# A change to a kernel

A Trainium2 kernel in raw Bass. Each change is traced through the code before it is run; then its result is given, and at the end why.

## The inputs

From the reference program:

~~~python
kernel_name = 'mk_dlrm_tower_d1_rec_r8_6b499e'
~~~

The reference program's inputs, by name, type and shape:

~~~text
dense_ctx: float32 [512, 16]
ids: int32 [512, 64]
tbl_0: float32 [1250, 16]
tbl_1: float32 [125000, 16]
tbl_2: float32 [1250, 16]
tbl_3: float32 [1000, 16]
tbl_4: float32 [125000, 16]
tbl_5: float32 [1000, 16]
tbl_6: float32 [12500, 16]
tbl_7: float32 [12500, 16]
tbl_8: float32 [125000, 16]
tbl_9: float32 [125000, 16]
tbl_10: float32 [12500, 16]
tbl_11: float32 [125000, 16]
tbl_12: float32 [1250, 16]
tbl_13: float32 [12500, 16]
tbl_14: float32 [1000, 16]
tbl_15: float32 [125000, 16]
tbl_16: float32 [12500, 16]
tbl_17: float32 [1000, 16]
tbl_18: float32 [1000, 16]
tbl_19: float32 [1000, 16]
tbl_20: float32 [12500, 16]
tbl_21: float32 [125000, 16]
tbl_22: float32 [1000, 16]
tbl_23: float32 [125000, 16]
tbl_24: float32 [125000, 16]
tbl_25: float32 [125000, 16]
tbl_26: float32 [12500, 16]
tbl_27: float32 [125000, 16]
tbl_28: float32 [1250, 16]
tbl_29: float32 [1000, 16]
tbl_30: float32 [1000, 16]
tbl_31: float32 [1000, 16]
tbl_32: float32 [125000, 16]
tbl_33: float32 [12500, 16]
tbl_34: float32 [12500, 16]
tbl_35: float32 [1250, 16]
tbl_36: float32 [12500, 16]
tbl_37: float32 [125000, 16]
tbl_38: float32 [1000, 16]
tbl_39: float32 [12500, 16]
tbl_40: float32 [125000, 16]
tbl_41: float32 [12500, 16]
tbl_42: float32 [12500, 16]
tbl_43: float32 [12500, 16]
tbl_44: float32 [12500, 16]
tbl_45: float32 [1250, 16]
tbl_46: float32 [1000, 16]
tbl_47: float32 [1000, 16]
tbl_48: float32 [1250, 16]
tbl_49: float32 [1000, 16]
tbl_50: float32 [1000, 16]
tbl_51: float32 [1250, 16]
tbl_52: float32 [1250, 16]
tbl_53: float32 [1250, 16]
tbl_54: float32 [1000, 16]
tbl_55: float32 [1000, 16]
tbl_56: float32 [1000, 16]
tbl_57: float32 [1000, 16]
tbl_58: float32 [1000, 16]
tbl_59: float32 [1000, 16]
tbl_60: float32 [1000, 16]
tbl_61: float32 [1000, 16]
tbl_62: float32 [1000, 16]
tbl_63: float32 [1000, 16]
W_top1: float32 [400, 512]
b_top1: float32 [512]
W_top2: float32 [512, 256]
b_top2: float32 [256]
W_top3: float32 [256, 1]
L0_rec_W0: float32 [128, 4096]
L0_rec_b0: float32 [128]
L0_rec_W1: float32 [128, 8192]
L0_rec_b1: float32 [128]
L0_rec_W2: float32 [128, 8192]
L0_rec_b2: float32 [128]
~~~

## The kernel

This version passes the check below. Lines that stand in the diff are not repeated here, as marked.

~~~python
import concourse.bass as bass
from concourse import mybir
from contextlib import ExitStack
F32 = mybir.dt.float32
F32R = mybir.dt.float32r
I32 = mybir.dt.int32
ALU = mybir.AluOpType
ACT = mybir.ActivationFunctionType
AX_X = mybir.AxisListType.X
P = 128
BATCH, FIELDS, DIM, DENSE = 512, 64, 16, 16
H = 128
TOP1, TOP2 = 512, 256
CB = 32
NC = CB * DIM
NCHUNK = BATCH // CB
GC = 4
NG = NCHUNK // GC
GB = GC * CB
SHIFTS = FIELDS // 2 + 1
T0 = (SHIFTS + 1) // 2
QT = 2
ITEMS = 1 + (T0 - 1) // QT
ZRING = 3
GPQ = P // DIM
NQ = NC // P
UF = NC // H
BATCHES = NQ * FIELDS // UF // 4
UNITS = 4 * BATCHES
PERQ = BATCHES // NQ
STEPS = {"fold0": (0, 0), "fold1": (1, 1), "add1": (2, 1), "add2": (3, 3), "add3": (4, 4)}
FOLDS = 2
LAST_BLOCK = len(STEPS) * NQ * NCHUNK - FOLDS
W2P = 16
W2F = FIELDS // W2P
W2RING = 4
W1P = 8
GATHERS = CB // 2
ITEM_AFTER = {1: 0, 6: 1, 11: 2, 16: 3, 22: 4, 29: 5, 37: 6, 44: 7, 51: 8}
G_AFTER = {20: 0, 25: 1, 30: 2, 34: 3}
X0T_AFTER = 29
W2_AFTER = [40 + 3 * p // 2 for p in range(W2P)]
MAKE_ITEM_AFTER = {1: 3, 2: 4, 4: 5, 5: 6, 7: 7, 9: 8, 11: 0, 12: 1, 14: 2}
MAKE_BD_AFTER = {1: (0,), 3: (1,), 5: (2,), 6: (3,)}
COPY_G_AFTER = {5: 0, 6: 1, 7: 2, 8: 3}
COPY_X0T_AFTER = 7
# ... lines 47 to 52 stand in the diff
    return GC * per_chunk * g + (per_chunk * c + more)
def steps_before(g, c, q, name, done=False):
    place = STEPS[name][0] + (1 if done else 0)
    if isinstance(g, int) and GC * g + c == 0 and q == 0:
        return {"add1": 0, "add2": 1, "add3": 2}[name] + (1 if done else 0)
    return at(g, c, NQ * len(STEPS), len(STEPS) * q + place - FOLDS)
def cin_tower(nc, ids, table, dense_t, consts, params, b1_row, w0a, w0b, w1, w2, wt1, wt2, out):
    ctx = ExitStack()
    with ctx:
        def sb(name, shape, dt=F32):
            return ctx.enter_context(nc.sbuf_tensor(name, shape, dt))
        def pb(name, shape):
            return ctx.enter_context(nc.psum_tensor(name, shape, F32))
        def sem(name):
            return ctx.enter_context(nc.semaphore(name))
        x0_dram = nc.dram_tensor("x0_scratch", (GC, 2 * FIELDS, NC), F32, kind="Internal").ap()
        const_sb = sb("const_sb", [P, GPQ + P + 2])
        mask = const_sb[:, 0:GPQ]
        ident = const_sb[:, GPQ:GPQ + P]
        vmax = const_sb[:, GPQ + P:GPQ + P + 1]
        voff = const_sb[:, GPQ + P + 1:GPQ + P + 2]
        rows_sb = sb("rows_sb", [P, NCHUNK * GATHERS], I32)
        rows_chunk = sb("rows_chunk", [P, GC, GATHERS], I32)
        carrier = sb("carrier", [P, 1])
        xg = sb("xg", [P, GC, GATHERS * DIM])
        w0_sb = sb("w0_sb", [P, T0, H])
        w1h = sb("w1h", [P, FIELDS, H], F32R)
        w1l = sb("w1l", [P, FIELDS, H], F32R)
        w2_sb = sb("w2_sb", [P, W2RING, W2F, H])
        xi = sb("xi", [P, 2, NC])
        xs = sb("xs", [P, ZRING, QT, NC])
        z = sb("z", [P, ZRING, QT, NC])
        x1h = sb("x1h", [P, 2, NC], F32R)
        x1l = sb("x1l", [P, 2, NC], F32R)
        x0t_sb = sb("x0t_sb", [P, 2, 2, P])
        batch_sb = sb("batch_sb", [P, PERQ, 3, NC])
        acc = sb("acc", [P, 3, NC])
        part = sb("part", [P, H])
        x2t = sb("x2t", [P, 2, NQ, H])
        b1_sb = sb("b1_sb", [P, H])
        x0bd = sb("x0bd", [P, 2, GPQ, FIELDS])
        g_sb = sb("g_sb", [P, FIELDS, GB])
        sums = sb("sums", [P, 3, BATCH])
        M1, M2 = TOP1 // P, TOP2 // P
        params_sb = sb("params_sb", [P, 3 + M1 + 2 * M2])
        bias = params_sb[:, 0:3]
        bt_sb = params_sb[:, 3:3 + M1 + M2]
        wt3_sb = params_sb[:, 3 + M1 + M2:3 + M1 + 2 * M2]
        bias_sums = sb("bias_sums", [P, 3])
        ids_sb = acc[:, 0, 0:NCHUNK * GATHERS].bitcast(I32)
        w1_raw = g_sb
        w0b_sb = batch_sb[:].rearrange("p a b n -> p (a b n)")[:, 0:(T0 - 1) * H]\
            .rearrange("p (t o) -> p t o", o=H)
        flat = xs[:].rearrange("p a b n -> p (a b n)")
        wt1_sb = flat[:, 0:3 * TOP1].rearrange("p (k m) -> p k m", m=TOP1)
        wt2_sb = flat[:, 3 * TOP1:3 * TOP1 + M1 * TOP2].rearrange("p (k m) -> p k m", m=TOP2)
        dense_sb = flat[0:DENSE, 3 * TOP1 + M1 * TOP2:3 * TOP1 + M1 * TOP2 + BATCH]
        wt1d_sb = xi[0:DENSE, 0, :]
        zflat = z[:].rearrange("p a b n -> p (a b) n")
        h1_sb = zflat[:, 0:M1, :]
        h2_sb = zflat[:, M1:M1 + M2, :]
        y_sb = acc[0:1, 0, :]
        w2_rest = batch_sb[:].rearrange("p a b n -> p (a b n)")[:, 0:(W2P - W2RING) * W2F * H]\
            .rearrange("p (f o) -> p f o", o=H)
        acc0 = pb("acc0", [P, NC])
        y_act_ps = [pb(f"y_act_ps_{i}", [P, NC]) for i in range(3)]
        y_dve_ps = [pb(f"y_dve_ps_{i}", [P, NC]) for i in range(2)]
        small_ps = pb("small_ps", [P, 512])
        x0t_ps = small_ps[:, 0:2 * P]
        s2_ps = small_ps[:, 2 * P:2 * P + CB]
        g_ps = pb("g_ps", [P, GPQ * FIELDS])
        g_last_ps = [g_ps, acc0]
        h1_ps = y_act_ps + y_dve_ps[0:1]
        h2_ps = [y_dve_ps[1], acc0]
        y_ps = g_ps[0:1, :]
        x3_ps = small_ps[:, 3 * P:3 * P + GB]
        const_loaded = sem("const_loaded")
        ids_loaded = sem("ids_loaded")
        params_loaded = sem("params_loaded")
        b1_loaded = sem("b1_loaded")
        w2_rest_loaded = [sem(f"w2_rest_loaded_{i}") for i in range(W2P // W2RING - 1)]
# ... lines 134 to 140 stand in the diff
        w1_loaded = [sem(f"w1_loaded_{i}") for i in range(2)]
        w1h_ready = sem("w1h_ready")
        w1l_ready = sem("w1l_ready")
        w2_loaded = [sem(f"w2_loaded_{i}") for i in range(W2RING)]
        bias_sums_ready = sem("bias_sums_ready")
        xi_loaded = [sem(f"xi_loaded_{i}") for i in range(2)]
        xs_loaded = [sem(f"xs_loaded_{i}") for i in range(ZRING)]
        z_ready = sem("z_ready")
        z_used = sem("z_used")
        x1_ready = sem("x1_ready")
        x1_split = sem("x1_split")
        x1_summed = sem("x1_summed")
        x1_sums_ready = sem("x1_sums_ready")
        x0t_done = sem("x0t_done")
        x0t_ready = sem("x0t_ready")
        y_done = sem("y_done")
        y_act = sem("y_act")
        y_dve = sem("y_dve")
        x2_step = sem("x2_step")
        x0bd_ready = sem("x0bd_ready")
        s2_done = sem("s2_done")
        s2_ready = sem("s2_ready")
        g_done = sem("g_done")
        g_ready = sem("g_ready")
        w2_used = sem("w2_used")
        x3_ready = sem("x3_ready")
        top_loaded = sem("top_loaded")
        h_done = sem("h_done")
        h_ready = sem("h_ready")
        y_stored = sem("y_stored")
        block = ctx.enter_context(nc.Block())
        def run_chunks(eng, chunk):
            chunk(0, 0, 0)
            with eng.Fori(0, NG - 1) as g:
                for c in range(1, GC + 1):
                    chunk(g, c, None)
# ... lines 177 to 184 stand in the diff
            sp.dma_start(w0_sb[:], w0a).then_inc(w0_loaded, 16)
            sp.dma_start(w0b_sb, w0b).then_inc(w0b_loaded, 16)
            for half in range(2):
                h = FIELDS // 2
                sp.dma_start(w1_raw[:, half * h:(half + 1) * h, :], w1[:, half * h:(half + 1) * h, :])\
# ... lines 190 to 199 stand in the diff
                for s2 in range(2):
                    sp.dma_start(xi[s2 * FIELDS:(s2 + 1) * FIELDS, par, :],
                                 x0_dram[s, 0:FIELDS, :]).then_inc(xi_loaded[par], 16)
            def load_xs(s, r):
                tiles = item_tiles(r)
                for s2 in range(1 if r == 0 else 2):
                    first = s2 + 2 * tiles[0]
                    src = x0_dram[s, first:first + FIELDS, :]
# ... lines 208 to 224 stand in the diff
                if k != NCHUNK - 1:
                    load_chunk(g, c + 1, range(ZRING, ITEMS))
                if not (k is not None and k + 2 >= NCHUNK):
# ... lines 228 to 234 stand in the diff
            sp.dma_start(dense_sb, dense_t).then_inc(top_loaded, 16)
            sp.wait_ge(h_ready, M1 + M2 + 1)
            sp.dma_start(out.rearrange("b a -> a b"), y_sb).then_inc(y_stored, 16)
            sp.wait_ge(y_stored, 16)
# ... lines 239 to 245 stand in the diff
                nc.gpsimd.tensor_tensor(carrier[:], vmax, voff, ALU.add)
                for j in range(GATHERS):
# ... lines 248 to 260 stand in the diff
            act.dma_start(const_sb[:], consts).then_inc(const_loaded, 16)
            act.dma_start(params_sb[:], params).then_inc(params_loaded, 16)
            def load_w2(p):
                act.dma_start(w2_sb[:, p % W2RING, :, :], w2[:, p * W2F:(p + 1) * W2F, :])\
                    .then_inc(w2_loaded[p % W2RING], 16)
            act.wait_ge(params_loaded, 16)
            nc.scalar.mul(bias_sums[:], bias, float(DIM)).then_inc(bias_sums_ready, 1)
            for p in range(W1P):
                fs = slice(p * FIELDS // W1P, (p + 1) * FIELDS // W1P)
                act.wait_ge(w1_loaded[2 * p // W1P], 16)
                nc.scalar.activation(w1h[:, fs, :], w1_raw[:, fs, :], ACT.Copy).then_inc(w1h_ready, 1)
            def copy_x0t(par, done):
                act.wait_ge(x0t_done, done)
# ... lines 274 to 284 stand in the diff
                b = (c - 1) % GC * CB + q * GPQ
                nc.scalar.activation(g_sb[:, :, b:b + GPQ].rearrange("p f b -> p b f"),
                                     bank[:].rearrange("p (b f) -> p b f", f=FIELDS),
                                     ACT.Copy).then_inc(g_ready, 1)
            def copy_s2(g, c):
                act.wait_ge(s2_done, at(g, c, 1, 0))
                nc.scalar.activation(sums[:, 1, bass.ds(at(g, c, CB, -CB), CB)], s2_ps, ACT.Copy)\
                    .then_inc(s2_ready, 1)
            def copy_x3(g):
                act.wait_ge(w2_used, W2P * g + W2P)
                nc.scalar.activation(sums[:, 2, bass.ds(GB * g, GB)], x3_ps, ACT.Identity,
# ... lines 296 to 304 stand in the diff
                        act.wait_ge(x2_step, steps_before(g, c - 1, NQ - 1, f"add{max(b, 1)}", done=True))
                    for i in range(3):
                        act.wait_ge(y_done, at(g, c, UNITS, 4 * j + i + 1))
                        for n in range(UF):
                            f = UF * (4 * b + i) + n
                            last = nc.scalar.activation(batch_sb[:, b, i, n * H:(n + 1) * H],
                                                        y_act_ps[i][:, n * H:(n + 1) * H], ACT.Copy,
                                                        scale=scale_of(par, q, f))
                        last.then_inc(y_act, 1)
                        for p in range(W2P - W2RING):
                            if c == GC and (W2_AFTER[p] + 1, W2_AFTER[p] + 2)[W2_AFTER[p] % 4 == 2] == 4 * j + i:
                                act.wait_ge(w2_used, W2P * g + p + 1)
                                load_w2(p + W2RING)
                    if k != 0 and j in COPY_G_AFTER:
                        if COPY_G_AFTER[j] == 0:
                            copy_s2(g, c)
                        copy_g(g, c, COPY_G_AFTER[j])
                    if k != NCHUNK - 1 and j == COPY_X0T_AFTER:
# ... lines 323 to 328 stand in the diff
                        for p in range(W2RING):
                            load_w2(p)
                    if c == GC and j == X3_AFTER:
                        copy_x3(g)
            run_chunks(act, chunk)
            act.wait_ge(x2_step, LAST_BLOCK)
            for i in range(1, W2P // W2RING):
                n = W2RING * W2F
                act.dma_start(w2_rest[:, (i - 1) * n:i * n, :], w2[:, i * n:(i + 1) * n, :])\
                    .then_inc(w2_rest_loaded[i - 1], 16)
            copy_s2(NG - 1, GC)
            for q in range(NQ):
                copy_g(NG - 1, GC, q)
            copy_x3(NG - 1)
            for m in range(M1):
                act.wait_ge(h_done, m + 1)
                nc.scalar.activation(h1_sb[:, m, :], h1_ps[m][:], ACT.Relu, bias=bt_sb[:, m:m + 1])\
                    .then_inc(h_ready, 1)
            for m in range(M2):
                act.wait_ge(h_done, M1 + m + 1)
                nc.scalar.activation(h2_sb[:, m, :], h2_ps[m][:], ACT.Relu, bias=bt_sb[:, M1 + m:M1 + m + 1])\
                    .then_inc(h_ready, 1)
            act.wait_ge(h_done, M1 + M2 + 1)
            nc.scalar.activation(y_sb, y_ps, ACT.Copy).then_inc(h_ready, 1)
        @block.vector
        def _(dve):
            dve.wait_ge(ids_loaded, 16)
            dve.wait_ge(const_loaded, 16)
# ... lines 357 to 397 stand in the diff
                first = isinstance(g, int) and GC * g + c == 0 and q == 0
                if not (first and name == "add1"):
                    dve.wait_ge(x2_step, steps_before(g, c, q, name) - (0 if first else place - needs))
            def fold0():
                nc.vector.tensor_reduce(part[:], acc[:].rearrange("p s (f o) -> p o (s f)", o=H), AX_X, ALU.add)\
                    .then_inc(x2_step, 1)
            def fold1(par, q):
                nc.vector.tensor_tensor(x2t[:, par, q, :], part[:], b1_sb[:], ALU.add).then_inc(x2_step, 1)
            def make_bd(g, c, q):
                par = (c - 1) % 2
                if q >= 2 or isinstance(g, int) and GC * g + c == NCHUNK:
                    dve.wait_ge(g_done, at(g, c, NQ, q - 1 - NQ))
                col = q // 2 * FIELDS
                nc.vector.tensor_tensor(
                    x0bd[:, q % 2, :, :],
                    x0t_sb[:, par, q % 2, col:col + FIELDS].unsqueeze(1).to_broadcast([P, GPQ, FIELDS]),
# ... lines 414 to 422 stand in the diff
                        f = UF * (4 * b + 3) + n
                        slot = batch_sb[:, b, 0, n * H:(n + 1) * H]
                        last = nc.vector.scalar_tensor_tensor(
                            out=slot, in0=y_dve_ps[j % 2][:, n * H:(n + 1) * H], scalar=scale_of(par, q, f),
                            in1=slot, op0=ALU.mult, op1=ALU.add)
                    last.then_inc(y_dve, 1)
                    folds = k != 0 or q > 0
                    if folds and b == 0:
                        wait_step(g, c, q, "fold0")
                        fold0()
# ... lines 433 to 443 stand in the diff
                        wait_step(g, c, q, f"add{b}")
                        nc.vector.tensor_tensor(acc[:], batch_sb[:, 0, :, :] if b == 1 else acc[:],
                                                batch_sb[:, b, :, :], ALU.add).then_inc(x2_step, 1)
                    if k != 0:
                        for e in MAKE_BD_AFTER.get(j, ()):
# ... lines 449 to 454 stand in the diff
                        dve.wait_ge(x1_summed, NCHUNK)
                        dve.wait_ge(bias_sums_ready, 1)
                        nc.vector.tensor_scalar(sums[:, 0, :], sums[:, 0, :], bias_sums[:, 0:1], None, ALU.add)\
                            .then_inc(x1_sums_ready, 1)
            run_chunks(dve, chunk)
            dve.wait_ge(x2_step, LAST_BLOCK)
            fold0()
            dve.wait_ge(x2_step, LAST_BLOCK + 1)
            fold1((NCHUNK - 1) % 2, NQ - 1)
            for q in range(2, NQ):
                make_bd(NG - 1, GC, q)
        @block.tensor
# ... lines 467 to 490 stand in the diff
                bank = g_last_ps[q % 2] if last else g_ps
                if q == 0:
                    pe.wait_ge(x2_step, LAST_BLOCK + FOLDS if last else steps_before(g, c, 0, "fold1", done=True))
                    for e in range(NQ):
                        mm = nc.tensor.matmul(s2_ps[:, e * GPQ:(e + 1) * GPQ], x2t[:, par, e, :], mask,
                                              start=True, stop=True)
                    mm.then_inc(s2_done, 1)
                elif not (last and q == 1):
                    pe.wait_ge(g_ready, at(g, c, NQ, q - NQ - (1 if last else 0)))
                pe.wait_ge(x0bd_ready, at(g, c, NQ, q + 1 - NQ))
                nc.tensor.matmul(bank[:], x2t[:, par, q, :], x0bd[:, q % 2, :, :].rearrange("p b f -> p (b f)"),
                                 start=True, stop=True).then_inc(g_done, 1)
            def use_w2(g, p):
                if p == 0:
                    pe.wait_ge(g_ready, NQ * GC * g + NQ * GC)
                rest = isinstance(g, int) and p >= W2RING
                if not rest:
                    pe.wait_ge(w2_loaded[p % W2RING], 16 * (W2P // W2RING) * g + 16 * (p // W2RING + 1))
                elif p % W2RING == 0:
                    pe.wait_ge(w2_rest_loaded[p // W2RING - 1], 16)
                for n in range(W2F):
                    f = p * W2F + n
                    w = w2_rest[:, f - W2RING * W2F, :] if rest else w2_sb[:, p % W2RING, n, :]
                    mm = nc.tensor.matmul(x3_ps, w, g_sb[:, f, :],
                                          start=(f == 0), stop=(f == FIELDS - 1))
# ... lines 516 to 523 stand in the diff
                        y_ps = y_act_ps[bank]
                        if not (k == 0 and j == 0):
                            pe.wait_ge(y_act, at(g, c, 3 * BATCHES, 3 * (j - 1) + bank + 1))
                    else:
                        y_ps = y_dve_ps[j % 2]
                        if not (k == 0 and j < 2):
                            pe.wait_ge(y_dve, at(g, c, BATCHES, j - 1))
                    cols = slice(q * P, (q + 1) * P)
                    nc.tensor.matmul(y_ps[:], x1h[:, par, cols], w1h[:, fs, :].rearrange("h f o -> h (f o)"),
                                     start=True, stop=False)
                    nc.tensor.matmul(y_ps[:], x1h[:, par, cols], w1l[:, fs, :].rearrange("h f o -> h (f o)"),
# ... lines 535 to 544 stand in the diff
                        transpose_x0((c + 1) % GC, g + (c + 1) // GC + 1)
                    if c == GC and u in W2_AFTER:
                        use_w2(g, W2_AFTER.index(u))
            run_chunks(pe, chunk)
            def top1(m, n):
                mm = nc.tensor.matmul(h1_ps[m][:], wt1_sb[:, n, m * P:(m + 1) * P], sums[:, n, :],
                                      start=False, stop=(n == 2))
                if n == 2:
                    mm.then_inc(h_done, 1)
            pe.wait_ge(top_loaded, 64)
            pe.wait_ge(x1_sums_ready, 1)
            for m in range(M1):
                if m < M1 - 1:
                    pe.wait_ge(y_act, 3 * BATCHES * NCHUNK - 2 + m)
                else:
                    pe.wait_ge(y_dve, BATCHES * NCHUNK - 1)
                nc.tensor.matmul(h1_ps[m][:], wt1d_sb[:, m * P:(m + 1) * P], dense_sb, start=True, stop=False)
                top1(m, 0)
            for q in range(NQ):
                make_g(NG - 1, GC, q)
                if q > 0:
                    pe.wait_ge(s2_ready, NCHUNK)
                    top1(q - 1, 1)
            top1(M1 - 1, 1)
            for p in range(W2P):
                use_w2(NG - 1, p)
            pe.wait_ge(x3_ready, NG)
            for m in range(M1):
                top1(m, 2)
            pe.wait_ge(y_dve, BATCHES * NCHUNK)
            for n in range(M1):
                pe.wait_ge(h_ready, n + 1)
                for m in range(M2):
                    mm = nc.tensor.matmul(h2_ps[m][:], wt2_sb[:, n, m * P:(m + 1) * P], h1_sb[:, n, :],
                                          start=(n == 0), stop=(n == M1 - 1))
                    if n == M1 - 1:
                        mm.then_inc(h_done, 1)
            for m in range(M2):
                pe.wait_ge(h_ready, M1 + m + 1)
                mm = nc.tensor.matmul(y_ps, wt3_sb[:, m:m + 1], h2_sb[:, m, :], start=(m == 0), stop=(m == M2 - 1))
            mm.then_inc(h_done, 1)
def kernel(**inputs):
    import numpy as _np
    import concourse.bacc as _bacc
    from concourse import mybir as _mybir
# ... lines 590 to 596 stand in the diff
    first = _np.tile(_np.arange(FIELDS), 2 * T0)
    second = (first + _np.repeat(_np.arange(2 * T0), FIELDS)) % FIELDS
    w0a = w0[:, first, second].reshape(H, T0, P).transpose(2, 1, 0)
    w0b = w0[:, second, first].reshape(H, T0, P).transpose(2, 1, 0)[:, :T0 - 1]
    consts = _np.zeros((P, GPQ + P + 2), _np.float32)
    consts[_np.arange(P), _np.arange(P) // DIM] = 1.0
    consts[_np.arange(P), GPQ + _np.arange(P)] = 1.0
    starts = [sum(sizes[:f]) for f in range(FIELDS)]
    consts[:, GPQ + P] = _np.tile([n - 1 for n in sizes], 2)
    consts[:, GPQ + P + 1] = _np.tile(starts, 2)
# ... lines 607 to 613 stand in the diff
        "params": _np.concatenate([column(inputs[n]) for n in (
            "L0_rec_b0", "L0_rec_b1", "L0_rec_b2", "b_top1", "b_top2", "W_top3")], axis=1),
        "b1_row": _np.asarray(inputs["L0_rec_b1"]).reshape(1, H),
        "w0a": w0a, "w0b": w0b,
        "w1": w1.transpose(1, 2, 0),
        "w2": w2.transpose(1, 2, 0), "wt1": inputs["W_top1"], "wt2": inputs["W_top2"],
    }
    nc = _bacc.Bacc("TRN2", target_bir_lowering=False, num_devices=1)
    arrays, args = {}, []
    for name, a in laid.items():
        a = _np.ascontiguousarray(a)
        arrays[f"in_{name}"] = a
        args.append(nc.dram_tensor(f"in_{name}", a.shape, _mybir.dt.from_np(a.dtype), kind="ExternalInput").ap())
    args.append(nc.dram_tensor("out_y", (BATCH, 1), _mybir.dt.float32, kind="ExternalOutput").ap())
    cin_tower(nc, *args)
    r = _run(nc, [arrays], core_ids=[0])
    return r.results[0]["out_y"]
~~~

## The check

Each version is built for the chip and then run in the instruction-level simulator with its race detector on. The run must end, and the outputs must be finite and agree with the reference within bounds. A version can fail by a data race, a semaphore race, a deadlock, NaN or inf, wrong values, a read of memory that it has not written, or a refusal by the build. The simulator fills memory that was never written with NaN and refuses most reads of bytes that still belong to an earlier tile.

## Change 1, to the kernel above

~~~diff
--- before.py
+++ after.py
@@ -47,6 +47,19 @@
 X1_AFTER = 12
 SPLIT_X1_AFTER = 13
 X3_AFTER = 15
+HALF = NC // 2
+HALF_GATHERS = GATHERS // 2
+HALF_ITEMS = 5
+EXTRA = 2 * HALF_ITEMS - ITEMS
+HALF_RING = [(k + 2) % ZRING for k in range(2 * HALF_ITEMS)]
+FIRST_HALF_AFTER = {3: 5, 7: 6, 11: 7, 15: 8, 19: 9}
+FIRST_ITEM_AFTER = {28: 0, 31: 1, 34: 2, 37: 3, 40: 4, 42: 5, 45: 6, 48: 7, 51: 8}
+FIRST_MAKE_HALF_AFTER = {0: 8, 1: 9}
+FIRST_MAKE_ITEM_AFTER = {3: 0, 4: 1, 5: 2, 6: 3, 7: 4, 8: 5, 9: 6, 10: 7, 11: 8, 12: 9, 13: 10, 14: 11}
+HALF_X1_AFTER = 5
+def half_tiles(k):
+    r = k % HALF_ITEMS
+    return [T0 - 1] if r == 0 else list(range(2 * QT * (r - 1), 2 * QT * r))
 def item_tiles(r):
     return [T0 - 1] if r == 0 else list(range(QT * (r - 1), QT * r))
 def at(g, c, per_chunk, more):
@@ -134,7 +147,13 @@
         rows_ready = sem("rows_ready")
         rows_copied = sem("rows_copied")
         gathered = [sem(f"gathered_{i}") for i in range(GC)]
+        gathered_first = sem("gathered_first")
         x0_stored = [sem(f"x0_stored_{i}") for i in range(GC)]
+        xi_first_loaded = sem("xi_first_loaded")
+        x1_first_ready = sem("x1_first_ready")
+        x1_first_split = sem("x1_first_split")
+        x0t_first_done = sem("x0t_first_done")
+        x0t_first_ready = sem("x0t_first_ready")
         w0_loaded = sem("w0_loaded")
         w0b_loaded = sem("w0b_loaded")
         w0_ready = sem("w0_ready")
@@ -177,8 +196,12 @@
             for c in range(1, GC):
                 chunk(NG - 1, c, GC * (NG - 1) + c)
         def scale_of(par, q, f):
-            col = (q // 2) * FIELDS + f
-            return x0t_sb[:, par, q % 2, col:col + 1]
+            col = (q % 2) * FIELDS + f
+            return x0t_sb[:, par, q // 2, col:col + 1]
+        xs_half = xs[:].rearrange("p a b n -> p a (b n)").rearrange("p a (t n) -> p a t n", n=HALF)
+        z_half = z[:].rearrange("p a b n -> p a (b n)").rearrange("p a (t n) -> p a t n", n=HALF)
+        def slot_gathers(s, uses):
+            return 16 * GATHERS * uses - (16 * HALF_GATHERS if s == 0 else 0)
         @block.sync
         def _(sp):
             sp.dma_start(ids_sb, ids).then_inc(ids_loaded, 16)
@@ -190,10 +213,14 @@
                     .then_inc(w1_loaded[half], 16)
             sp.dma_start(b1_sb[:], b1_row.to_broadcast([P, H])).then_inc(b1_loaded, 16)
             def store_x0(uses, s):
-                sp.wait_ge(gathered[s], 16 * GATHERS * uses)
+                sp.wait_ge(gathered[s], slot_gathers(s, uses))
+                for m in range(2):
+                    store_half(s, m)
+            def store_half(s, m):
                 for b2 in range(2):
-                    cols = slice(b2 * NC // 2, (b2 + 1) * NC // 2)
-                    src = xg[b2 * FIELDS:(b2 + 1) * FIELDS, s, :].unsqueeze(1).to_broadcast([FIELDS, 2, NC // 2])
+                    cols = slice((2 * m + b2) * P, (2 * m + b2 + 1) * P)
+                    src = xg[b2 * FIELDS:(b2 + 1) * FIELDS, s, m * P:(m + 1) * P]\
+                        .unsqueeze(1).to_broadcast([FIELDS, 2, P])
                     sp.dma_start(x0_dram[s, :, cols].rearrange("(copy f) n -> f copy n", f=FIELDS), src)\
                         .then_inc(x0_stored[s], 16)
             def load_xi(s, par):
@@ -208,17 +235,37 @@
                     src = bass.AP(src.tensor, src.offset, [[NC, FIELDS], [2 * NC, len(tiles)], [1, NC]])
                     sp.dma_start(xs[s2 * FIELDS:(s2 + 1) * FIELDS, r % ZRING, 0:len(tiles), :], src)\
                         .then_inc(xs_loaded[r % ZRING], 16 if r else 32)
-            def load_chunk(g, c, items, first=False):
+            def load_chunk(g, c, items):
                 s = c % GC
                 if items[0] == 0:
-                    sp.wait_ge(x0_stored[s], 32 * g + 32 * (c // GC + 1))
+                    sp.wait_ge(x0_stored[s], 64 * g + 64 * (c // GC + 1))
                     load_xi(s, c % 2)
                 for r in items:
-                    if not (first and r < ZRING):
-                        sp.wait_ge(z_ready, at(g, c, ITEMS, r - ZRING + 1))
+                    sp.wait_ge(z_ready, at(g, c, ITEMS, r - ZRING + 1 + EXTRA))
                     load_xs(s, r)
-            store_x0(1, 0)
-            load_chunk(0, 0, range(ITEMS), True)
+            def load_half(m):
+                cols = slice(m * HALF, (m + 1) * HALF)
+                for s2 in range(2):
+                    sp.dma_start(xi[s2 * FIELDS:(s2 + 1) * FIELDS, 0, cols], x0_dram[0, 0:FIELDS, cols])\
+                        .then_inc(xi_loaded[0] if m else xi_first_loaded, 16)
+                for k in range(m * HALF_ITEMS, (m + 1) * HALF_ITEMS):
+                    tiles = half_tiles(k)
+                    if k >= ZRING:
+                        sp.wait_ge(z_ready, k - ZRING + 1)
+                    for s2 in range(1 if len(tiles) == 1 else 2):
+                        first = s2 + 2 * tiles[0]
+                        src = x0_dram[0, first:first + FIELDS, cols]
+                        src = bass.AP(src.tensor, src.offset, [[NC, FIELDS], [2 * NC, len(tiles)], [1, HALF]])
+                        sp.dma_start(xs_half[s2 * FIELDS:(s2 + 1) * FIELDS, HALF_RING[k], 0:len(tiles), :], src)\
+                            .then_inc(xs_loaded[HALF_RING[k]], 32 if len(tiles) == 1 else 16)
+            sp.wait_ge(gathered_first, 16 * HALF_GATHERS)
+            store_half(0, 0)
+            sp.wait_ge(x0_stored[0], 32)
+            load_half(0)
+            sp.wait_ge(gathered[0], slot_gathers(0, 1))
+            store_half(0, 1)
+            sp.wait_ge(x0_stored[0], 64)
+            load_half(1)
             store_x0(1, 1)
             load_chunk(0, 1, range(ZRING))
             def chunk(g, c, k):
@@ -228,7 +275,7 @@
                     store_x0(g + (c + 2) // GC + 1, (c + 2) % GC)
                     load_chunk(g, c + 2, range(ZRING))
             run_chunks(sp, chunk)
-            sp.wait_ge(z_ready, ITEMS * NCHUNK)
+            sp.wait_ge(z_ready, ITEMS * NCHUNK + EXTRA)
             sp.dma_start(wt1_sb, wt1[0:3 * H, :].rearrange("(k p) m -> p k m", p=H)).then_inc(top_loaded, 16)
             sp.dma_start(wt1d_sb, wt1[3 * H:3 * H + DENSE, :]).then_inc(top_loaded, 16)
             sp.dma_start(wt2_sb, wt2.rearrange("(k p) m -> p k m", p=P)).then_inc(top_loaded, 16)
@@ -239,7 +286,7 @@
         @block.gpsimd
         def _(pool):
             pool.wait_ge(rows_ready, 1)
-            def gather(chunk, copies, s):
+            def gather(chunk, copies, s, first=False):
                 nc.gpsimd.tensor_copy(rows_chunk[:, s, :], rows_sb[:, bass.ds(GATHERS * chunk, GATHERS)])\
                     .then_inc(rows_copied, 1)
                 pool.wait_ge(rows_copied, copies)
@@ -248,13 +295,13 @@
                     nc.gpsimd.indirect_dma_start(
                         out=xg[:, s, j * DIM:(j + 1) * DIM], out_offset=None, in_=table,
                         in_offset=bass.IndirectOffsetOnAxis(ap=rows_chunk[:, s, j:j + 1], axis=0))\
-                        .then_inc(gathered[s], 16)
+                        .then_inc(gathered_first if first and j < HALF_GATHERS else gathered[s], 16)
             for c in range(GC):
-                gather(c, c + 1, c)
+                gather(c, c + 1, c, c == 0)
             with pool.Fori(0, NG - 1) as g:
                 for c in range(GC):
                     pool.wait_ge(x0t_done, GC * g + c + 1)
-                    pool.wait_ge(x0_stored[c], 32 * g + 32)
+                    pool.wait_ge(x0_stored[c], 64 * g + 64)
                     gather(GC * g + c + GC, GC * g + c + GC + 1, c)
         @block.scalar
         def _(act):
@@ -274,11 +321,19 @@
                 nc.scalar.activation(x0t_sb[:, par, :, :].rearrange("p m c -> p (m c)"), x0t_ps, ACT.Copy)\
                     .then_inc(x0t_ready, 1)
             def make_x1(g, c):
-                act.wait_ge(z_used, at(g, c, ITEMS, 2 * ITEMS))
+                act.wait_ge(z_used, at(g, c, ITEMS, 2 * ITEMS + EXTRA))
                 nc.scalar.activation(x1h[:, (c + 1) % 2, :], acc0[:], ACT.Identity, bias=bias[:, 0:1])\
                     .then_inc(x1_ready, 1)
-            copy_x0t(0, 1)
-            make_x1(0, -1)
+            def make_half_x1(m, ready):
+                cols = slice(m * HALF, (m + 1) * HALF)
+                act.wait_ge(z_used, (m + 1) * HALF_ITEMS)
+                nc.scalar.activation(x1h[:, 0, cols], acc0[:, cols], ACT.Identity, bias=bias[:, 0:1])\
+                    .then_inc(ready, 1)
+            act.wait_ge(x0t_first_done, 1)
+            nc.scalar.activation(x0t_sb[:, 0, 0, :], x0t_ps[:, 0:P], ACT.Copy).then_inc(x0t_first_ready, 1)
+            make_half_x1(0, x1_first_ready)
+            act.wait_ge(x0t_done, 1)
+            nc.scalar.activation(x0t_sb[:, 0, 1, :], x0t_ps[:, P:2 * P], ACT.Copy).then_inc(x0t_ready, 1)
             def copy_g(g, c, q):
                 act.wait_ge(g_done, at(g, c, NQ, q + 1 - NQ))
                 bank = g_last_ps[q % 2] if isinstance(g, int) and GC * g + c == NCHUNK else g_ps
@@ -296,9 +351,14 @@
                                      bias=bias_sums[:, 2:3]).then_inc(x3_ready, 1)
             def chunk(g, c, k):
                 par = c % 2
-                act.wait_ge(x0t_ready, at(g, c, 1, 1))
+                if k == 0:
+                    act.wait_ge(x0t_first_ready, 1)
+                else:
+                    act.wait_ge(x0t_ready, at(g, c, 1, 1))
                 for j in range(BATCHES):
                     q, b = j // PERQ, j % PERQ
+                    if k == 0 and j == BATCHES // 2:
+                        act.wait_ge(x0t_ready, 1)
                     if q > 0:
                         act.wait_ge(x2_step, steps_before(g, c, q - 1, f"add{max(b, 1)}", done=True))
                     elif k != 0:
@@ -323,6 +383,8 @@
                         if k != 0:
                             act.wait_ge(x0bd_ready, at(g, c, NQ, 0))
                         copy_x0t(1 - par, at(g, c, 1, 2))
+                    if k == 0 and j == HALF_X1_AFTER:
+                        make_half_x1(1, x1_ready)
                     if k != NCHUNK - 1 and j == X1_AFTER:
                         make_x1(g, c)
                     if (c == GC or k == NCHUNK - 1) and j == 0:
@@ -357,41 +419,70 @@
             nc.vector.tensor_scalar(rows_sb[:], ids_sb, vmax, voff, ALU.min, ALU.add).then_inc(rows_ready, 1)
             dve.wait_ge(w0_loaded, 16)
             dve.wait_ge(w0b_loaded, 16)
+            dve.wait_ge(gathered_first, 16 * HALF_GATHERS)
             nc.vector.tensor_tensor(w0_sb[FIELDS:P, 0, :], w0_sb[FIELDS:P, 0, :], w0b_sb[FIELDS:P, 0, :], ALU.add)
             nc.vector.tensor_tensor(w0_sb[:, 1:T0 - 1, :], w0_sb[:, 1:T0 - 1, :], w0b_sb[:, 1:T0 - 1, :], ALU.add)\
                 .then_inc(w0_ready, 1)
-            for p in range(W1P):
+            def make_w1l(p):
                 fs = slice(p * FIELDS // W1P, (p + 1) * FIELDS // W1P)
                 dve.wait_ge(w1h_ready, p + 1)
                 nc.vector.tensor_tensor(w1l[:, fs, :], w1_raw[:, fs, :], w1h[:, fs, :].bitcast(F32), ALU.subtract)\
                     .then_inc(w1l_ready, 1)
-            def make_item(g, c, r, first):
+            def make_half_item(k):
+                if k == 0:
+                    dve.wait_ge(xi_first_loaded, 32)
+                if k == HALF_ITEMS:
+                    dve.wait_ge(xi_loaded[0], 32)
+                s = HALF_RING[k]
+                dve.wait_ge(xs_loaded[s], 32 * (HALF_RING[:k].count(s) + 1))
+                if k >= ZRING:
+                    dve.wait_ge(z_used, k - ZRING + 1)
+                tiles = len(half_tiles(k))
+                rows = FIELDS if tiles == 1 else P
+                m = k // HALF_ITEMS
+                nc.vector.tensor_tensor(z_half[0:rows, s, 0:tiles, :],
+                                        xi[0:rows, 0, m * HALF:(m + 1) * HALF].unsqueeze(1)
+                                        .to_broadcast([rows, tiles, HALF]),
+                                        xs_half[0:rows, s, 0:tiles, :], ALU.mult).then_inc(z_ready, 1)
+            def split_half_x1(m, ready, split):
+                cols = slice(m * HALF, (m + 1) * HALF)
+                dve.wait_ge(ready, 1)
+                nc.vector.scalar_tensor_tensor(out=x1l[:, 0, cols], in0=acc0[:, cols], scalar=bias[:, 0:1],
+                                               in1=x1h[:, 0, cols].bitcast(F32), op0=ALU.add, op1=ALU.subtract)\
+                    .then_inc(split, 1)
+            def make_item(g, c, r):
                 par = (c + 1) % 2
                 if r == 0:
                     dve.wait_ge(xi_loaded[par], 32 * (GC // 2) * g + 32 * ((c + 1) // 2 + 1))
                 per = ITEMS // ZRING
-                dve.wait_ge(xs_loaded[r % ZRING], at(g, c, 32 * per, 32 * (per + r // ZRING + 1)))
-                if not (first and r < ZRING):
-                    dve.wait_ge(z_used, at(g, c, ITEMS, ITEMS + r - ZRING + 1))
+                extra = HALF_RING.count(r % ZRING) - per
+                dve.wait_ge(xs_loaded[r % ZRING], at(g, c, 32 * per, 32 * (per + r // ZRING + 1 + extra)))
+                dve.wait_ge(z_used, at(g, c, ITEMS, ITEMS + r - ZRING + 1 + EXTRA))
                 tiles = len(item_tiles(r))
                 rows = FIELDS if r == 0 else P
                 nc.vector.tensor_tensor(z[0:rows, r % ZRING, 0:tiles, :],
                                         xi[0:rows, par, :].unsqueeze(1).to_broadcast([rows, tiles, NC]),
                                         xs[0:rows, r % ZRING, 0:tiles, :], ALU.mult).then_inc(z_ready, 1)
+            def sum_x1(g, c):
+                nc.vector.tensor_reduce(sums[:, 0, bass.ds(at(g, c, CB, CB), CB)],
+                                        acc0[:].rearrange("p (b d) -> p b d", d=DIM),
+                                        AX_X, ALU.add).then_inc(x1_summed, 1)
             def split_x1(g, c):
                 par = (c + 1) % 2
                 dve.wait_ge(x1_ready, at(g, c, 1, 2))
                 nc.vector.scalar_tensor_tensor(out=x1l[:, par, :], in0=acc0[:], scalar=bias[:, 0:1],
                                                in1=x1h[:, par, :].bitcast(F32), op0=ALU.add, op1=ALU.subtract)\
                     .then_inc(x1_split, 1)
-                nc.vector.tensor_reduce(sums[:, 0, bass.ds(at(g, c, CB, CB), CB)],
-                                        acc0[:].rearrange("p (b d) -> p b d", d=DIM),
-                                        AX_X, ALU.add).then_inc(x1_summed, 1)
-            for r in range(ITEMS):
-                make_item(0, -1, r, True)
-            split_x1(0, -1)
-            for r in range(ZRING):
-                make_item(0, 0, r, False)
+                sum_x1(g, c)
+            for p in range(W1P // 2):
+                make_w1l(p)
+            for k in range(HALF_ITEMS):
+                make_half_item(k)
+            make_w1l(W1P // 2)
+            split_half_x1(0, x1_first_ready, x1_first_split)
+            for p in range(W1P // 2 + 1, W1P):
+                make_half_item(HALF_ITEMS + p - W1P // 2 - 1)
+                make_w1l(p)
             dve.wait_ge(b1_loaded, 16)
             def wait_step(g, c, q, name):
                 place, needs = STEPS[name]
@@ -414,9 +505,14 @@
                     mask.unsqueeze(2).to_broadcast([P, GPQ, FIELDS]), ALU.mult).then_inc(x0bd_ready, 1)
             def chunk(g, c, k):
                 par = c % 2
-                dve.wait_ge(x0t_ready, at(g, c, 1, 1))
+                if k == 0:
+                    dve.wait_ge(x0t_first_ready, 1)
+                else:
+                    dve.wait_ge(x0t_ready, at(g, c, 1, 1))
                 for j in range(BATCHES):
                     q, b = j // PERQ, j % PERQ
+                    if k == 0 and j == BATCHES // 2:
+                        dve.wait_ge(x0t_ready, 1)
                     dve.wait_ge(y_act, at(g, c, 3 * BATCHES, 3 * j + 1))
                     dve.wait_ge(y_done, at(g, c, UNITS, 4 * j + 4))
                     for n in range(UF):
@@ -433,11 +529,16 @@
                     elif folds and b == 1:
                         wait_step(g, c, q, "fold1")
                         fold1(par if q > 0 else 1 - par, (q - 1) % NQ)
-                    if j in MAKE_ITEM_AFTER:
+                    if k == 0 and j in FIRST_MAKE_HALF_AFTER:
+                        make_half_item(FIRST_MAKE_HALF_AFTER[j])
+                    if k == 0 and j in FIRST_MAKE_ITEM_AFTER:
+                        r = FIRST_MAKE_ITEM_AFTER[j]
+                        make_item(g, c + r // ITEMS, r % ITEMS)
+                    if k != 0 and j in MAKE_ITEM_AFTER:
                         r = MAKE_ITEM_AFTER[j]
                         ahead = 1 if r < ZRING else 0
                         if not (k is not None and k + 1 + ahead >= NCHUNK):
-                            make_item(g, c + ahead, r, False)
+                            make_item(g, c + ahead, r)
                     if b > 0:
                         dve.wait_ge(y_act, at(g, c, 3 * BATCHES, 3 * j + 3))
                         dve.wait_ge(y_dve, at(g, c, BATCHES, j + 1))
@@ -449,6 +550,9 @@
                             make_bd(g, c, e)
                     if k == NCHUNK - 1 and j >= BATCHES - 4 and j < BATCHES - 2:
                         make_bd(g, c + 1, j - (BATCHES - 4))
+                    if k == 0 and j == HALF_X1_AFTER:
+                        split_half_x1(1, x1_ready, x1_split)
+                        sum_x1(0, -1)
                     if k != NCHUNK - 1 and j == SPLIT_X1_AFTER:
                         split_x1(g, c)
                     if k == NCHUNK - 1 and j == SPLIT_X1_AFTER:
@@ -467,24 +571,35 @@
         def _(pe):
             pe.wait_ge(w0_ready, 1)
             def use_item(g, c, r):
-                pe.wait_ge(z_ready, at(g, c, ITEMS, ITEMS + r + 1))
+                pe.wait_ge(z_ready, at(g, c, ITEMS, ITEMS + r + 1 + EXTRA))
                 tiles = item_tiles(r)
                 rows = FIELDS if r == 0 else P
                 for n, t in enumerate(tiles):
                     mm = nc.tensor.matmul(acc0[:], w0_sb[0:rows, t, :], z[0:rows, r % ZRING, n, :],
                                           start=(r == 0), stop=(r == ITEMS - 1 and n == len(tiles) - 1))
                 mm.then_inc(z_used, 1)
+            def use_half_item(k):
+                pe.wait_ge(z_ready, k + 1)
+                tiles = half_tiles(k)
+                rows = FIELDS if len(tiles) == 1 else P
+                m, r = k // HALF_ITEMS, k % HALF_ITEMS
+                for n, t in enumerate(tiles):
+                    mm = nc.tensor.matmul(acc0[:, m * HALF:(m + 1) * HALF], w0_sb[0:rows, t, :],
+                                          z_half[0:rows, HALF_RING[k], n, :], start=(r == 0),
+                                          stop=(r == HALF_ITEMS - 1 and n == len(tiles) - 1))
+                mm.then_inc(z_used, 1)
             def transpose_x0(s, uses):
-                pe.wait_ge(gathered[s], 16 * GATHERS * uses)
+                pe.wait_ge(gathered[s], slot_gathers(s, uses))
                 for m in range(2):
                     mm = nc.tensor.transpose(x0t_ps[:, m * P:(m + 1) * P], xg[:, s, m * P:(m + 1) * P], ident)
                 mm.then_inc(x0t_done, 1)
             pe.wait_ge(const_loaded, 16)
-            transpose_x0(0, 1)
-            for r in range(ITEMS):
-                use_item(0, -1, r)
-            pe.wait_ge(w1l_ready, W1P)
-            pe.wait_ge(w1h_ready, W1P)
+            pe.wait_ge(gathered_first, 16 * HALF_GATHERS)
+            nc.tensor.transpose(x0t_ps[:, 0:P], xg[:, 0, 0:P], ident).then_inc(x0t_first_done, 1)
+            for k in range(HALF_ITEMS):
+                use_half_item(k)
+            pe.wait_ge(gathered[0], slot_gathers(0, 1))
+            nc.tensor.transpose(x0t_ps[:, P:2 * P], xg[:, 0, P:2 * P], ident).then_inc(x0t_done, 1)
             def make_g(g, c, q):
                 par = (c - 1) % 2
                 last = isinstance(g, int) and GC * g + c == NCHUNK
@@ -516,8 +631,17 @@
                 mm.then_inc(w2_used, 1)
             def chunk(g, c, k):
                 par = c % 2
-                pe.wait_ge(x1_split, at(g, c, 1, 1))
+                if k == 0:
+                    pe.wait_ge(x1_first_split, 1)
+                else:
+                    pe.wait_ge(x1_split, at(g, c, 1, 1))
+                item_after = FIRST_ITEM_AFTER if k == 0 else ITEM_AFTER
                 for u in range(UNITS):
+                    if k == 0 and u < 4 * PERQ and u % 2 == 0:
+                        pe.wait_ge(w1h_ready, u // 2 + 1)
+                        pe.wait_ge(w1l_ready, u // 2 + 1)
+                    if k == 0 and u == UNITS // 2:
+                        pe.wait_ge(x1_split, 1)
                     q, j, bank = u // (4 * PERQ), u // 4, u % 4
                     fs = slice(UF * (u % (4 * PERQ)), UF * (u % (4 * PERQ)) + UF)
                     if bank < 3:
@@ -535,10 +659,12 @@
                                      start=False, stop=False)
                     nc.tensor.matmul(y_ps[:], x1l[:, par, cols], w1h[:, fs, :].rearrange("h f o -> h (f o)"),
                                      start=False, stop=True).then_inc(y_done, 1)
-                    if k != NCHUNK - 1 and u in ITEM_AFTER:
-                        if ITEM_AFTER[u] == 0:
+                    if k == 0 and u in FIRST_HALF_AFTER:
+                        use_half_item(FIRST_HALF_AFTER[u])
+                    if k != NCHUNK - 1 and u in item_after:
+                        if item_after[u] == 0:
                             pe.wait_ge(x1_summed, at(g, c, 1, 1))
-                        use_item(g, c, ITEM_AFTER[u])
+                        use_item(g, c, item_after[u])
                     if k != 0 and u in G_AFTER:
                         make_g(g, c, G_AFTER[u])
                     if k != NCHUNK - 1 and u == X0T_AFTER:
@@ -590,7 +716,7 @@
     from concourse.bass_utils import run_bass_kernel_spmd as _run
     tables = [_np.asarray(inputs[f"tbl_{f}"]) for f in range(FIELDS)]
     sizes = [t.shape[0] for t in tables]
-    ids = _np.asarray(inputs["ids"]).reshape(NCHUNK, 2, GATHERS, FIELDS)
+    ids = _np.asarray(inputs["ids"]).reshape(NCHUNK, 2, 2, HALF_GATHERS, FIELDS)
     w0 = _np.asarray(inputs["L0_rec_W0"]).reshape(H, FIELDS, FIELDS)
     w1 = _np.asarray(inputs["L0_rec_W1"]).reshape(H, H, FIELDS)
     w2 = _np.asarray(inputs["L0_rec_W2"]).reshape(H, H, FIELDS)
@@ -607,7 +733,7 @@
     def column(a):
         return _np.asarray(a).reshape(-1, P).T
     laid = {
-        "ids": ids.transpose(1, 3, 0, 2).reshape(P, NCHUNK * GATHERS),
+        "ids": ids.transpose(2, 4, 0, 1, 3).reshape(P, NCHUNK * GATHERS),
         "table": _np.concatenate(tables, axis=0),
         "dense_t": _np.asarray(inputs["dense_ctx"]).T,
         "consts": consts,
~~~

### Trace

1. Hunks in order.
- Constants and `half_tiles`: HALF=256, HALF_GATHERS=8, HALF_ITEMS=5, EXTRA=1, `HALF_RING`=2,0,1,2,0,1,2,0,1,2, and new schedule tables.
- Semaphores: `gathered_first`, `xi_first_loaded`, and the `x1_first_*` and `x0t_first_*` names.
- `scale_of` swaps the roles of `q // 2` and `q % 2` on `x0t_sb`. Views `xs_half` and `z_half`; `slot_gathers`.
- Sync: `store_x0` becomes two `store_half` calls with new columns of `x0_dram`; `load_half`; the z_ready counts gain EXTRA.
- Pool: chunk 0's first eight gathers signal `gathered_first`; the x0_stored unit becomes 64.
- Scalar: chunk 0's x0t and x1 are made by halves.
- Vector: half items, a half split, `sum_x1`, interleaved `make_w1l`, and chunk 0's schedule.
- Tensor: half items, two separate transposes, and chunk 0's waits.
- Host: `ids` becomes (16,2,2,8,64), transposed (2,4,0,1,3).

2. Gather counts. Chunk 0 raises `gathered_first` to 8*16=128 and `gathered[0]` to 128. `slot_gathers(0, 1)` is 256-128=128, and use 2 gives 384=128+256. Slots 1 to 3 keep 256 per use. Each store is four DMAs, hence 64, matching `64 * g + 64`. The wait for 32 on `x0_stored[0]` comes before the second half's stores are issued, so only the first two DMAs can meet it. These close.

3. Ring. Half items use slot 0 three times, slot 1 three times and slot 2 four times. Chunk 1's item 0 goes to slot 0, after half item 9 in slot 2, so the order stays cyclic.
`load_chunk(0, 1, ...)` at r=0 waits z_ready 9-3+1+1=8, which is half item 7, the last reader of slot 0. `make_item(0,0,2)` waits `xs_loaded[2]` for 32*(3+0+1+1)=160: four half uses plus its own. A single-tile half load adds 32 in one DMA, the others 16+16. The half views hold four tiles of 256, exactly QT*NC. In the last trip the final z_ready is 9*16+1=145, as waited. These close.

4. Could chunk 0 deadlock? Before its chunk loop, Vector makes half items 0 to 7; the highest z_used wait there is 5, met before `x1_first_split`.
- Half item 8, after j=0, waits z_used 6; PE gives it after u=3.
- Half item 9, after j=1, waits 7; PE gives it after u=7.
- PE uses half item 9 after u=19, giving z_used 10. Scalar and Vector need that at j=5, whose units end at 23.
- Item 3 at Vector j=6 waits z_used 11. PE uses item 0 after u=28, which needs x1_summed 1 (Vector, j=5), y_act 19 (Scalar, j=6, first bank) and z_ready 11 (Vector, j=3). None needs Vector past j=6.
- Chunk 2's item 0 at j=12 waits 17, met after u=45; the last, at j=14, waits 19, met after u=51.

At u=14 PE waits w1h and w1l for 8, all made before Vector's chunk loop. No cycle appears.

5. `acc0` by halves. Half item 5 has `start=(r == 0)`, which by the Trainium skill's PSUM page clears written-bits of the whole bank, not data. The first half's group is complete by then, so its sums stay. Half item 5 follows u=3, itself after `x1_first_split`, which comes after Scalar's read through `x1_first_ready`. Thus Scalar's read and Vector's split of half 0 are over by then; `sum_x1` reads half 0 again after half item 9. Item 0 waits `x1_summed`, after the split and the reduction. This closes.

6. `small_ps`. PE transposes into `x0t_ps[:, 0:P]`; Scalar copies it after `x0t_first_done`. PE then waits `gathered[0]` and transposes into `x0t_ps[:, P:2 * P]`, the same 2 KiB bank. Does a wait put Scalar's read before that write? PE's waits in between are z_ready 1 to 5 and `gathered[0]`. Vector's items 0 to 4 depend on w1h 1 to 4, not on the copy, and no PE wait names `x0t_first_ready` there. The columns are disjoint, so the bytes do not race. The bank is shared, however, and the PSUM page calls simultaneous access by two engines a collision. Usually the copy has time to finish during five items and the second gathers, but nothing orders the pair. This stays a possible fault.

7. New data layout. Host partition is (b2, f) and column is (chunk, m, j), so the sample within a chunk is 16m+8b2+j. `store_half` writes it at column (2m+b2)*128+16j, which equals sample*16. The samples stay in reference order, and output order is right.
The transpose gives `x0t_sb[j*16+d, par, m, b2*64+f]`. Quarter q covers columns q*128 onward, so q=2m+b2, m=q//2, b2=q%2. The new `scale_of`, `x0t_sb[:, par, q // 2, col:col + 1]` with `col = (q % 2) * FIELDS + f`, matches.
For chunk 0, quarters 0 and 1 need only m=0. The first-half transpose supplies it and `x0t_first_ready` guards it; j=8 waits `x0t_ready` for m=1. This closes.

8. Are there other readers of `x0t_sb`? `make_bd` has `col = q // 2 * FIELDS` and reads `x0t_sb[:, par, q % 2, col:col + FIELDS]`. These lines are in the printed kernel and in no hunk; the hunk nearby starts at the `mask.unsqueeze(2)` line. By hand:
- q=0 reads m=0, b2=0: quarter 0, right.
- q=1 reads m=1, b2=0: quarter 2, samples 16..23 instead of 8..15.
- q=2 reads m=0, b2=1: quarter 1, samples 8..15 instead of 16..23.
- q=3 reads m=1, b2=1: right.

Could a matching swap downstream repair it? `make_g` multiplies `x2t[:, par, q, :]` by `x0bd[:, q % 2, ...]`. `x2t` for q comes from `x1h` columns q*P with the new `scale_of`, so it holds quarter q's own samples. `copy_g` puts the result at `b = ... + q * GPQ`, with no swap.
For q=1 and q=2, then, `g_sb` holds products of one sample's x2 with another sample's x0, in every chunk. All bytes are written and finite.

9. Consequence. `use_w2` contracts `g_sb` into `x3_ps`, `copy_x3` writes `sums[:, 2, ...]`, and `top1(m, 2)` feeds it to the top layers. Half of the 512 samples carry a wrong third-layer sum. The x1 and x2 sums stay correct: `s2_ps` uses `mask`, not `x0bd`.

10. Ranking. The mismatch in `make_bd` is certain on every schedule: the layout of `x0t_sb` changed and only one of its two readers followed. The unordered second transpose of step 6 shares a bank but no bytes, and would be met earlier only if the detector reports the bank. Counts, ring and chunk 0's progress hold. The run is expected to finish with finite outputs that disagree with the reference.

Verdict before the run: it gives wrong values (chance of passing: 3 in 100).

### Result

The version failed with a data race.

~~~text
PsumBankConflict: PSUM bank conflict (core 0): PE WRITE(small_ps) and the earlier Activation READ(small_ps) both use PSUM bank 6, partitions 0-31, and nothing orders them: the earlier instruction is Activation instruction #12 and engine PE is only synchronized with Activation instructions through #7.
Prior Instruction I-933 : ACT Activation wait:S[x0t_first_done]>=1 out=[dt.float32@x0t_sb_set:[[512, 128], [1, 128]]] in=[dt.float32@small_ps_set:[[512, 128], [1, 128]], 0, 1, 0] func=ActivationFunctionType.Copy  update:S[x0t_first_ready]++1
Current Instruction I-6143 :  PE Matmult wait:S[gathered_0]>=128 out=[dt.float32@small_ps_set+128:[[512, 128], [1, 128]]] in=[dt.float32@const_sb_set+8:[[138, 128], [1, 128]], dt.float32@xg_set+128:[[1024, 128], [1, 128]]] start_tensor_calc=True stop_tensor_calc=True is_transpose=True tile_size=(128, 128) tile_position=(0, 0)  update:S[x0t_done]++1
~~~

## Trying a fix

Step 6 found it: PE I-6143 writes small_ps bank 6 with no order after Activation #12, I-933, which reads it; PE knows Activation only through #7. PE must wait for x0t_first_ready. Step 8's stale `make_bd` indices also need mending, or wrong values follow.

~~~diff
--- before.py
+++ after.py
@@ -499,8 +499,8 @@
                 if q >= 2 or isinstance(g, int) and GC * g + c == NCHUNK:
                     dve.wait_ge(g_done, at(g, c, NQ, q - 1 - NQ))
-                col = q // 2 * FIELDS
+                col = q % 2 * FIELDS
                 nc.vector.tensor_tensor(
                     x0bd[:, q % 2, :, :],
-                    x0t_sb[:, par, q % 2, col:col + FIELDS].unsqueeze(1).to_broadcast([P, GPQ, FIELDS]),
+                    x0t_sb[:, par, q // 2, col:col + FIELDS].unsqueeze(1).to_broadcast([P, GPQ, FIELDS]),
                     mask.unsqueeze(2).to_broadcast([P, GPQ, FIELDS]), ALU.mult).then_inc(x0bd_ready, 1)
             def chunk(g, c, k):
@@ -599,4 +599,5 @@
             for k in range(HALF_ITEMS):
                 use_half_item(k)
+            pe.wait_ge(x0t_first_ready, 1)
             pe.wait_ge(gathered[0], slot_gathers(0, 1))
             nc.tensor.transpose(x0t_ps[:, P:2 * P], xg[:, 0, P:2 * P], ident).then_inc(x0t_done, 1)
~~~

The copy that raises `x0t_first_ready` needs only the first transpose, already issued, and work that PE does not gate, so the new wait orders the bank without a cycle. `make_bd` now reads m = q // 2 and b2 = q % 2, as `scale_of` does; its semaphore counts stay. The remaining risk is another unordered access in chunk 0 that the first stop hid, or `acc0` read whole after half item 5 cleared its written-bits. Passing is likelier than not. Chance of passing: 85 in 100.

The patched version passed the check.

The run confirms that one `pe.wait_ge(x0t_first_ready, 1)` orders the bank, and the check found no further fault behind it; the patched version was not run on a chip. The wait cures the fault and gives up the freedom of the second transpose to run before or during Scalar's first-half copy. It could equally stand after the `gathered[0]` wait. No run tested the `make_bd` swap alone, so the run does not prove it needed.

## Why change 1 failed

By the Trainium skill's PSUM page, two engines on one bank and quadrant need an order, even at disjoint columns. Before the change, both transposes came before one `x0t_done`, and the next transpose came after PE's `x1_split` wait, which follows Scalar's copy through `make_x1`. On a chip, by the PSUM page, an overlap raises `PSUM_COLLISION` and can corrupt the read; whether the two overlap depends on timing (not run).

The trace in hindsight. Step 6 found the exact pair and noted that "nothing orders the pair", but closed with "This stays a possible fault". It added "Usually the copy has time to finish", without counting that Scalar's copy sits behind all eight w1h copies while PE is ordered only after four.

Step 10 then ranked it below the wrong values: "shares a bank but no bytes", met earlier only if the detector reports the bank. The check runs a race detector, and the PSUM page's rule is bank and quadrant, not bytes. A missing order holds on every schedule, and this pair lies in the start-up, long before any output is compared, so it had to come first.

Steps 7 and 8 stand: `make_bd` kept the old `q % 2` and `q // 2` roles. The patched version swaps them. The failing run stopped too early to show its wrong values (not run). The recounted ring, gather and chunk 0 counts in steps 2 to 4 hold.

To carry over. When a change splits one PSUM write into two with another engine's read between, check that a wait orders that read before the second write to the same bank and quadrant, even at disjoint columns. An unordered pair in the start-up ranks above wrong values at the output.
